# A change to a kernel

A Trainium2 kernel in raw Bass. Each change is traced through the code before it is run; then its result is given, and at the end why.

## The inputs

From the reference program:

~~~python
kernel_name = 'mk_gps_d1_gnn_r8_49f28c'
~~~

The reference program's inputs, by name, type and shape:

~~~text
x: float32 [1250, 512]
src: int32 [40000]
dst: int32 [40000]
L0_gnn_W1: float32 [512, 1024]
L0_gnn_att_src1: float32 [8, 128]
L0_gnn_att_dst1: float32 [8, 128]
L0_gnn_b1: float32 [1024]
L0_gnn_W2: float32 [1024, 512]
L0_gnn_att_src2: float32 [8, 64]
L0_gnn_att_dst2: float32 [8, 64]
L0_gnn_b2: float32 [512]
L0_mix_w_qkv: float32 [512, 1536]
L0_mix_ln_gamma: float32 [512]
L0_mix_ln_beta: float32 [512]
L0_mix_w_out: float32 [512, 512]
L0_mix_b_out: float32 [512]
L0_ffn_router_w: float32 [64, 512]
L0_ffn_w1: float32 [256, 512]
L0_ffn_b1: float32 [256]
L0_ffn_w2: float32 [512, 256]
L0_ffn_b2: float32 [512]
~~~

## The kernel

This version passes the check below. Parts that the changes do not touch are left out, as marked.

~~~python
from contextlib import ExitStack
import concourse.bass as bass
from concourse import mybir
F32 = mybir.dt.float32
BF16 = mybir.dt.bfloat16
I32 = mybir.dt.int32
I16 = mybir.dt.int16
U16 = mybir.dt.uint16
U32 = mybir.dt.uint32
ALU = mybir.AluOpType
ACT = mybir.ActivationFunctionType
AX = mybir.AxisListType.X
R = 125
BANK = 512
# ... lines 15 to 20 left out
class Semaphores:
    def __init__(self, nc):
        self.nc, self.held, self.old = nc, [], []
    def new(self, name):
# ... lines 25 to 29 left out
        for sem in sems:
# ... lines 31 to 41 left out
        self.N, self.D = x.shape
        self.T = self.N // R
        self.E = src.shape[0]
        self.ET = self.E // R
        self.H, self.C1 = att.shape
        self.C2 = att2.shape[1]
# ... lines 48 to 56 left out
class Chain:
    def __init__(self, engine, sem, base=0):
        self.engine, self.sem, self.base, self.n = engine, sem, base, 0
    def at(self, base):
        self.base, self.n = base, 0
    def __call__(self, instruction):
        self.n += 1
        instruction.then_inc(self.sem, 1)
        self.engine.wait_ge(self.sem, self.base + self.n)
# ... lines 66 to 76 left out
class Counting:
    G, BASE = 2, 16
    W = 28
    BEFORE = 13
    NB = 10
    TOFF = 2048
    def __init__(self, s, ctx, nc):
# ... lines 84 to 88 left out
        def sb(name, shape, dt=F32):
            return ctx.enter_context(nc.sbuf_tensor(name, shape, dt))
# ... lines 91 to 121 left out
def project(nc, s, cnt, src, dst, x, w1, wqkv, att_src1, att_dst1, w2, att_src2, att_dst2, arena, arena2, WQKV, QK, V, CT, ident,
            identb, adcol, w2att, h1_dram, rows_dram):
    T, KC, H, D, C1, C2, HC, N, ET = s.T, s.KC, s.H, s.D, s.C1, s.C2, s.HC, s.N, s.ET
    G, DIG, BASE, W, NB = cnt.G, cnt.DIG, cnt.BASE, cnt.W, cnt.NB
# ... lines 126 to 136 left out
    with ExitStack() as ctx:
        def sb(name, shape, dt=F32):
            return ctx.enter_context(nc.sbuf_tensor(name, shape, dt))
        def ps(name, shape, dt=F32):
            return ctx.enter_context(nc.psum_tensor(name, shape, dt))
        def sem(name):
            return s.sems.new(name)
        xs = [sb(f"x_in{i}", [R, D]) for i in range(2)]
        xn = [sb(f"xn{i}", [R, D]) for i in range(2)]
        pieces = []
        def part(of, at, p, n):
# ... lines 148 to 163 left out
        rows = part(arena2, 7 * HC2, 2 * H, N)
        att1, watt = sb("att1_T", [128, 2 * H]), sb("w1_att", [128, KC, 2 * H])
        stat, mv = sb("ln_stat", [R, 2, 6]), sb("ln_mean_var", [R, 2, 2])
        rstd, var_eps, scratch = (sb(f"ln_{n}", [R, 2]) for n in ("rstd", "var_eps", "scratch"))
# ... lines 168 to 185 left out
        xn_ready, xT_done, xT_out, qk_done, qk_out, h1_done, h1_out, v_done, v_out = (sem(n) for n in (
# ... lines 187 to 261 left out
        def _(dve):
# ... lines 263 to 274 left out
            def normalise(u):
                if u:
                    dve.wait_ge(root_done, u)
                else:
                    root_guess(dve, link, rstd[:, :], var_eps[:, :], mv[:, :, 1])
                    newton(dve, link, rstd[:, :], var_eps[:, :], scratch[:, :])
                for i in range(2):
                    if u:
                        dve.wait_ge(xT_done, 2 * u - 1 + i)
                    dve.tensor_scalar(xn[i][:, :], xs[i][:, :], mv[:, i, 0:1], rstd[:, i:i + 1], ALU.subtract, ALU.mult)\
                       .then_inc(xn_ready, 1)
                dve.wait_ge(xn_ready, 2 * u + 2)
# ... lines 287 to 384 left out
        def _(act):
# ... lines 386 to 393 left out
            def keep_xT(t):
                u, i = divmod(t, 2)
                act.wait_ge(xT_done, t + 1)
                if u >= 2:
                    act.wait_ge(row_done, u - 1)
                act.activation(xT[u % 2][:, :, i * R:(i + 1) * R], (p_v if t == 1 else p_xT)[:, 0:KC * R].rearrange("p (k r) -> p k r", k=KC),
                               ACT.Copy).then_inc(xT_out, 1)
# ... lines 401 to 422 left out
            def keep_counts(a):
                act.wait_ge(unpacked_ready, a + 1)
                act.activation(CT[:, :, a * P2:(a + 1) * P2], unpacked.rearrange("p g j c -> p (g j) c"), ACT.Copy,
                               accum_out=cnt.found[:, a:a + 1]).then_inc(counts_out, 1)
# ... lines 427 to 461 left out
        def _(pe):
            def turn(t):
                pe.wait_ge(xn_ready, t + 1)
                if t > 1:
                    pe.wait_ge(xT_out, t)
                to = p_v if t == 1 else p_xT
                for k in range(KC):
                    last = pe.transpose(to[:, k * R:(k + 1) * R], xn[t % 2][:, k * 128:(k + 1) * 128], ident[0:R, 0:R])
                last.then_inc(xT_done, 1)
# ... lines 471 to 586 left out
def general_path(nc, s, cnt, CT):
    T, ET, N = s.T, s.ET, s.N
    COLS = [(k * 4 * R, min(4 * R, (T - 4 * k) * R)) for k in range(3)]
    flag = cnt.wrong_i[0:1, 0:1]
    with ExitStack() as ctx:
        def sb(name, shape, dt=F32):
            return ctx.enter_context(nc.sbuf_tensor(name, shape, dt))
        sem = s.sems.new
# ... lines 595 to 600 left out
        onehot, used, done, out, key_ready, begun, iotas, pool_chain = (sem(f"general_{n}") for n in (
# ... lines 602 to 657 left out
def attend(nc, s, x, gamma, beta, w_out, b_out, QK, V, CT, weights, arena, ident, identb, rows_dram, mask_dram, oT_dram, wc_dram,
           x_bias_dram, h1_dram, pair0, peaks, adcol, as8, as2, shift_dram, shift_rows, rstd, var_eps, scratch, last_heads, opened):
    T, KC, H, D, N = s.T, s.KC, s.H, s.D, s.N
    M = 2 * D // 128
    C = D // H
    PAIRS = H // 2
# ... lines 664 to 669 left out
    RING = 4
    HALF = T // 2
# ... lines 672 to 679 left out
    with ExitStack() as ctx:
        def sb(name, shape, dt=F32):
            return ctx.enter_context(nc.sbuf_tensor(name, shape, dt))
        def ps(name, shape, dt=F32):
            return ctx.enter_context(nc.psum_tensor(name, shape, dt))
        sem = s.sems.new
# ... lines 686 to 688 left out
        bias = weights[0:R, at_w:at_w + D]
# ... lines 690 to 693 left out
        last = L[:, H:H + 2, :].rearrange("p a n -> p (a n)").bitcast(BF16)
        cb = last[:, 0:N].rearrange("p (t r) -> p t r", t=T)
        mk = [last[:, N:2 * N], last[:, 2 * N:3 * N]]
        junk = [last[:, 3 * N:4 * N], sb("see_1_junk", [R, N], BF16)[:, :]]
        gcol, bcol = sb("mix_gamma", [128, KC]), sb("mix_beta", [128, KC])
        mean_m, one_row = sb("mix_mean", [128, 128]), sb("one_row", [1, R])
        at = [sb(f"relu_scores{i}", [R, 2, 2, P2]) for i in range(RING)]
        oT = [sb(f"mix_heads_T{i}", [128, PAIRS, P2]) for i in range(2)]
        bcolb = oT[1][:, :, 0:R]
        stat, mv = sb("mix_stat", [R, 6]), sb("mix_mv", [R, 2])
# ... lines 704 to 706 left out
        rows, tiny, minus_big = shift_rows[1][0:2 * H, 0, :], *(small[:, i:i + 1] for i in range(2))
        p_s = [ps(f"p_scores{i}", [R, BANK]) for i in range(4)]
        p_o = [ps(f"p_heads{i}", [128, BANK]) for i in range(2)]
# ... lines 710 to 721 left out
        see_done, seen, tiny_ready, logs_ready, cols_ready, shift_rows_done, shift_rows_out, shift_stored, shift_chain = (sem(n) for n in (
# ... lines 723 to 807 left out
        def _(act):
# ... lines 809 to 817 left out
            def mask_part(t, half):
# ... lines 819 to 824 left out
                act.activation(mk[t % 2][:, half * HALF * R:(half + 1) * HALF * R].rearrange("p (t r) -> p t r", r=R),
                               p_mb[:, 0:HALF * RS].rearrange("p (t r) -> p t r", r=RS)[:, :, 0:R], ACT.Identity, scale=BIG,
                               bias=minus_big[:, 0:1]).then_inc(mask_ready if half else mask_half, 1)
# ... lines 828 to 850 left out
            for j in opened.WEIGHTS:
                act.wait_ge(first_added[j], 1)
                act.activation(QK[j][0:R, :], QK[j][0:R, :], ACT.Exp, bias=as2[:, j, 0:1]).then_inc(first_weights, 1)
            act.wait_ge(first_weights, len(opened.WEIGHTS))
        @block.vector
        def _(dve):
            mix, count = Chain(dve, mix_chain), Chain(dve, count_chain)
# ... lines 858 to 862 left out
            def keep_bias():
                dve.wait_ge(bias_done, 1)
                dve.tensor_copy(bias, p_y[0:R, :]).then_inc(bias_out, 1)
            def stats(t):
                dve.wait_ge(back_done, t + 1)
                mix(dve.bn_stats(stat[:, :], p_y[0:R, :]))
                dve.sem_inc(stats_read, 1)
                mix(dve.bn_aggr(mv[:, :], stat[:, :]))
                root_guess(dve, mix, rstd[:, t:t + 1], var_eps[:, t:t + 1], mv[:, 1:2])
                dve.sem_inc(guess_ready, 1)
            def self_loops(t):
                own = CT[:, t, t * R:(t + 1) * R]
# ... lines 875 to 879 left out
            def see(t, h):
# ... lines 881 to 887 left out
                dve.sem_inc(turns, 1)
                dve.tensor_tensor_reduce(out=junk[n % 2], in0=a_src[:, h, :], in1=mk[t % 2], scale=1.0, scalar=-3.0e38, op0=ALU.add,
                                         op1=ALU.max, accum_out=peaks[:, t, h:h + 1]).then_inc(see_done, 1)
            def shift_columns():
# ... lines 892 to 897 left out
                dve.sem_inc(cols_ready, 1)
                dve.tensor_scalar(as8[0:R, :, :], a, 1.0 - SLOPE, None, ALU.mult)
                link(dve.tensor_scalar(as2[:, :, :], a, SLOPE, None, ALU.mult))
            def shift_part(k):
                t0, t1 = SHIFTS[k]
                dve.wait_ge(shift_rows_done, k + 1)
                dve.tensor_copy(rows[:, t0 * R:t1 * R], p_m[0:2 * H, 0:(t1 - t0) * R]).then_inc(shift_rows_out, 1)
            def scale_log(t):
                dve.wait_ge(logs_ready, t + 1)
                count(dve.scalar_tensor_tensor(L[:, t, :], L[:, t, :], BIG, L[:, t, :], ALU.mult, ALU.min))
                dve.sem_inc(logs_scaled, 1)
# ... lines 909 to 913 left out
            def first_log_counts(j):
                dve.wait_ge(first_made[j], 1)
                dve.tensor_tensor(QK[j][0:R, :], QK[j][0:R, :], L[:, j, :], ALU.add).then_inc(first_added[j], 1)
# ... lines 917 to 950 left out
            dve.sem_inc(seen, 1)
# ... lines 952 to 957 left out
            dve.tensor_copy(oT[(STEPS - 1) % 2][:, PAIRS - 1, :], p_o[q % 2][:, 0:P2]).then_inc(o_out, 1)
            dve.wait_ge(o_out, q + 1)
        @block.tensor
        def _(pe):
# ... lines 962 to 994 left out
            def heads_back(t):
                step, i = divmod(t, 2)
                pe.wait_ge(o_out, PAIRS * (step + 1))
# ... lines 998 to 1050 left out
def gat_sums(nc, s, layer, C, haug, result_of, as8, as2, shift_dram, logs, p, rows, first=None, ffn=None):
    T, N, H = s.T, s.N, s.H
    PAIRS = H // 2
    W = C + 1
    BOTH = 2 * W <= BANK // 3
    OW = 2 * W if BOTH else W
    PB = BANK // OW
    NB = -(-T // PB)
# ... lines 1059 to 1063 left out
    with ExitStack() as ctx:
        def sb(name, shape, dt=F32):
            return ctx.enter_context(nc.sbuf_tensor(f"{name}_{layer}", shape, dt))
        def sem(name):
            return s.sems.new(f"{name}_{layer}")
        total, inv = sb("total", [R, T]), sb("inv_total", [R, T])
        p_o = [[ctx.enter_context(nc.psum_tensor(f"p_sums{i}{b}_{layer}", [128, BANK], F32)) for b in range(NB)] for i in range(2)]
# ... lines 1071 to 1073 left out
        exponents_ready, logits, weights, used, inv_ready, sums_out, evac_chain = (sem(n) for n in (
            "exponents_ready", "logits_ready", "weights_ready", "weights_used", "inv_total_ready", "sums_out",
            "evac_chain"))
        s.sems.begin_at(T, used)
        s.sems.begin_at(2 * T, sums_out)
# ... lines 1079 to 1084 left out
            EARLY = opened.BY_DMA
        else:
            READY, EARLY = 0, ()
# ... lines 1088 to 1093 stand in the diff
        s.sems.clear_old()
        block = ctx.enter_context(nc.Block())
        @block.sync
        def _(sp):
            def load(h, i):
                sp.dma_start(rows[i].rearrange("p q n -> p (q n)"), shift_dram[ds(h, 1), :].to_broadcast([128, 2 * N]))\
                  .then_inc(rows_loaded[i], 16)
            if first:
                by_rows(sp, h1_loaded, haug[:, 1, :, :].rearrange("p t w -> p (t w)"), h1_dram[1].rearrange("r t w -> r (t w)"))
                for u in range(1, PAIRS):
                    sp.wait_ge(exponents_ready, (2 * u - 1) * T)
                    load(2 * u, 0)
                    if u + 1 < PAIRS:
                        sp.wait_ge(h1_loaded, 32 * u)
                        if u + 2 == PAIRS:
# ... lines 1109 to 1115 left out
            else:
# ... lines 1117 to 1127 left out
                sp.dma_start(f.gnn_bias[:, :], gnn_bias[None, :].to_broadcast([R, s.D])).then_inc(last_loaded, 16)
                sp.dma_start(f.b2b[:, :], ffn_b2[None, :].to_broadcast([R, s.D])).then_inc(last_loaded, 16)
                with nc.allow_non_contiguous_dma(reason="one short vector, once"):
                    sp.dma_start(f.b1c[:, :], ffn_b1.rearrange("(f p) -> p f", p=128)).then_inc(last_loaded, 16)
                sp.wait_ge(last_loaded, 32 * T + 48)
        @block.vector
        def _(dve):
            link = Chain(dve, evac_chain)
            LINKS = NB
            def exponents(u, i, j, made=1):
# ... lines 1138 to 1141 left out
                dve.scalar_tensor_tensor(p[j], rows[i][:, 0, :], as8[:, j, ds(h, 1)], rows[i][:, 1, :], ALU.add, ALU.max)\
                   .then_inc(exponents_ready, made)
            def plus_log_count(h, j):
                dve.wait_ge(exponents_ready, h * T + j + 1)
                dve.tensor_tensor(p[j][0:R, :], p[j][0:R, :], logs[0:R, j, :], ALU.add).then_inc(logits, 1)
            def inverse_totals(h, i):
                link.at(h * LINKS)
                own = i * W if BOTH else 0
                dve.wait_ge(used, (h + 2) * T)
                dve.wait_ge(sums_out, (h + 2) * T)
                for b, (d0, d1) in enumerate(banks):
                    sums = p_o[i][b][0:R, 0:(d1 - d0) * OW].rearrange("p (d w) -> p d w", w=OW)[:, :, own:own + W]
# ... lines 1154 to 1159 stand in the diff
                    for j in range(T):
                        if first and i == 0 and READY and j + LA in opened.MADE:
                            pass
# ... lines 1163 to 1170 left out
            if READY:
                dve.sem_inc(exponents_ready, READY)
                dve.sem_inc(logits, len(opened.ADDED))
            for j in range(READY, LA):
                exponents(0, 0, j, 1 + (READY > 0 and j + 1 in opened.MADE))
            pair(0, first=True)
# ... lines 1177 to 1183 stand in the diff
                for i in range(2):
                    for j in BY_DMA:
                        if first and i == 0 and j in EARLY:
                            continue
                        pool.wait_ge(exponents_ready, (2 * u + i) * T + j + 1)
                        pool.sem_inc(turns, 1)
                        pool.dma_start(p[j], logs[:, j, :], accum_op=ALU.add).then_inc(added[j], 16)
            if READY:
                pair(0, first=True)
            with pool.Fori(1 if READY else 0, PAIRS) as u:
                pair(u)
        @block.scalar
        def _(act):
            def exp(h, j, first=False):
                if j in EARLY:
                    if not first:
                        act.wait_ge(added[j], 16 * h)
                elif j in BY_DMA:
                    act.wait_ge(added[j], 16 * (h + 1))
                else:
                    act.wait_ge(logits, h * NV + BY_VECTOR.index(j) + 1)
                act.activation(p[j][0:R, :], p[j][0:R, :], ACT.Exp, bias=as2[:, j, ds(h, 1)]).then_inc(weights, 1)
            def result(u, i, d):
                own = i * W if BOTH else 0
                b, at = d // PB, d % PB * OW + own
                act.wait_ge(inv_ready, 2 * u + i + 1)
                act.activation(result_of(u, i, d), p_o[i][b][0:R, at:at + C], ACT.Copy, scale=inv[:, d:d + 1]).then_inc(sums_out, 1)
            def pair(u, first=False):
                for i in range(2):
                    for j in range(T):
                        if not (first and i == 0 and READY and j in opened.WEIGHTS):
                            exp(2 * u + i, j, first and i == 0)
# ... lines 1216 to 1218 left out
            if ffn:
                for n, to in enumerate(f.kept):
                    act.wait_ge(turned, n + 1)
                    b = p_o[n // NB][n % NB][0:128, :] if n else p_o[0][0][0:128, 0:to.shape[1]]
                    act.activation(to, b if n in (0, 3, 4) else b.rearrange("p (k c) -> p k c", c=128), ACT.Copy).then_inc(turned_out, 1)
                for b in range(NB - 1):
                    act.wait_ge(late_done, b + 1)
                    t0, t1 = 4 * b, min(4 * b + 4, T)
                    act.activation(late_rows[:, t0 * R:t1 * R], p_o[1][b + 1][0:2 * LOT, 0:(t1 - t0) * R], ACT.Copy).then_inc(late_out, 1)
            if READY:
                act.sem_inc(weights, len(opened.WEIGHTS))
# ... lines 1230 to 1236 stand in the diff
        def _(pe):
            def head(u, i, values_of):
                h = 2 * u + i
                pe.wait_ge(sums_out, (h + 1) * T)
                for j in range(T):
                    pe.wait_ge(weights, h * T + j + 1)
                    own = 0 if BOTH else i * W
                    values = values_of(u, j, slice(own, own + OW))
                    for d in range(T):
                        last = pe.matmul(p_o[i][d // PB][0:R, d % PB * OW:(d % PB + 1) * OW], p[j][0:R, d * R:(d + 1) * R], values,
                                         start=j == 0 and d % PB == 0, stop=j == T - 1 and (d % PB == PB - 1 or d == T - 1))
                    last.then_inc(used, 1)
            def kept(u, j, part):
                return haug[:, ds(u, 1), j, part].rearrange("p a w -> p (a w)")
# ... lines 1251 to 1257 left out
            else:
                for n, turn in enumerate(f.turns):
                    for k, (_, raw, w) in enumerate(turn):
                        K = raw.shape[0]
# ... lines 1262 to 1276 left out
def second_layer(nc, s, h1, b1, w2att, rows_dram, masks, mask_dram, peaks, spare, w2_sb, hT, haug, f, router_w, ffn_w1, ffn_w2, heads_dram,
                 wc_dram, mix_dram, heads_room, y_room, room, rows_room, rstd, var_eps, scratch, adcol, as8, as2, cols, z, nm, ident,
                 shift_dram, shift_rows):
    T, H, N, C1, C2, K, D = s.T, s.H, s.N, s.C1, s.C2, s.HC // 128, s.D
    D2 = H * C2
    KC = s.KC
    LOT = H // 2
    RING = 3
# ... lines 1285 to 1287 left out
    SIDES, HALF_ROW = 2, 64
# ... lines 1289 to 1292 left out
    with ExitStack() as ctx:
        def sb(name, shape, dt=F32):
            return ctx.enter_context(nc.sbuf_tensor(name, shape, dt))
        def ps(name, shape):
            return ctx.enter_context(nc.psum_tensor(name, shape, F32))
        sem = s.sems.new
        junk = [sb(f"see_2_junk{i}", [R, N], BF16) for i in range(2)]
        WC = sb("mix_w_centred", [128, KC, D])
        sb("end_of_h1", [R, H1_TAIL])
        b1c, stat, mv = sb("b1_columns", [128, K]), sb("late_mix_stat", [R, 2, 6]), sb("late_mix_mean_var", [R, 2, 2])
        rows, a_src = spare[0][0:2 * H, :], spare
# ... lines 1304 to 1326 left out
        x_added, y_stored = ([sem(f"second_{n}{i}") for i in range(RING)] for n in ("x_added", "mix_stored"))
# ... lines 1328 to 1330 left out
        def _(sp):
            def load(h):
# ... lines 1333 to 1338 left out
                sp.dma_start(a_src[h % 2], rows_dram[h:h + 1, :].to_broadcast([128, N])).then_inc(src_loaded[h % 2], 16)
# ... lines 1340 to 1345 left out
            def store(t):
                sp.wait_ge(x_added[t % RING], 16 * (t // RING + 1))
# ... lines 1348 to 1360 left out
            sp.dma_start(rows_dram, rows[0:H, :]).then_inc(stored, 16)
# ... lines 1362 to 1375 left out
            for i in range(RING):
                sp.wait_ge(y_stored[i], 32 * len(range(i, T, RING)))
            sp.dma_start(shift_rows[0].rearrange("p q n -> p (q n)"), shift_dram[0:1, :].to_broadcast([128, 2 * N])).then_inc(rows_loaded, 16)
# ... lines 1379 to 1386 left out
        def _(pool):
            pool.wait_ge(T_done, K)
            pool.memset(columns[:, :, :, :, C2:C2 + 1], 1.0).then_inc(ones_ready, 1)
            pool.wait_ge(guess_ready, 1)
            newton(pool, Chain(pool, root_chain), rstd[:, T - 2:T], var_eps[:, T - 2:T], scratch[:, T - 2:T])
            pool.sem_inc(roots_ready, 1)
            for t in range(T):
                pool.wait_ge(y_out, t + 1)
                pool.dma_start(y[t % RING], mix_dram[t * R:(t + 1) * R, :], accum_op=ALU.add).then_inc(x_added[t % RING], 16)
            pool.wait_ge(ones_ready, 1)
        @block.scalar
        def _(act):
# ... lines 1399 to 1402 left out
            def keep_product(t):
                act.wait_ge(y_done, t + 1)
                if t >= RING:
                    act.wait_ge(y_stored[t % RING], 32 * (t // RING))
                if t == T - 2:
                    act.wait_ge(roots_ready, 1)
                act.activation(y[t % RING], p_y[t % 2], ACT.Copy, scale=rstd[:, t:t + 1]).then_inc(y_out, 1)
            act.wait_ge(loaded, 16)
            for k in range(K):
# ... lines 1412 to 1414 left out
                act.activation(hT[k][:, c2:c2 + w2], p_t[k % 2][2][:, 0:w2], ACT.Relu, bias=b1c[:, k:k + 1]).then_inc(T_act, 1)
            for b, (c0, w) in enumerate(CB):
                act.wait_ge(row_done, b + 1)
                act.activation(rows[:, c0:c0 + w], p_a[b][HALF_ROW:HALF_ROW + 2 * H, 0:w], ACT.Copy).then_inc(part_out, 1)
# ... lines 1419 to 1430 left out
        def _(dve):
# ... lines 1432 to 1436 left out
            def late_stats():
# ... lines 1438 to 1443 left out
                dve.sem_inc(guess_ready, 1)
            def score_rows(b):
# ... lines 1446 to 1448 left out
                dve.tensor_tensor(rows[:, c0:c0 + w], rows[:, c0:c0 + w], p_a[b][0:2 * H, 0:w], ALU.add).then_inc(row_out, 1)
            def see(h, t):
# ... lines 1451 to 1458 left out
                dve.sem_inc(turns, 1)
                dve.tensor_tensor_reduce(out=junk[n % 2][:, :], in0=row, in1=masks[t], scale=1.0,
                                         scalar=-3.0e38, op0=ALU.add, op1=ALU.max, accum_out=peaks[:, t, h:h + 1]).then_inc(seen, 1)
# ... lines 1462 to 1468 left out
            for h in range(H):
# ... lines 1470 to 1475 left out
                if h % LOT == LOT - 1:
# ... lines 1477 to 1482 left out
                    dve.sem_inc(cols_ready, 1)
        @block.tensor
        def _(pe):
            def product(t):
                step, i = divmod(t, 2)
                if t == 0:
                    pe.wait_ge(wc_loaded, 16)
                    pe.wait_ge(guess_ready, 1)
                if i == 0:
                    pe.wait_ge(oT_loaded[step % 2], 16 * (step // 2 + 1))
                if t >= 2:
                    pe.wait_ge(y_out, t - 1)
                for k in range(KC):
                    last = pe.matmul(p_y[t % 2], oT[step % 2][:, k, i * R:(i + 1) * R], WC[:, k, :], start=k == 0, stop=k == KC - 1)
                last.then_inc(y_done, 1)
            def turn(k):
                if k >= 2:
                    pe.wait_ge(T_act, k - 1)
                    pe.wait_ge(T_vec, k - 1)
                for t in range(T):
                    at = k % 2 * (C1 + 1)
                    last = pe.transpose(p_t[k % 2][t // 4][:, t % 4 * R:(t % 4 + 1) * R], h1[:, k // 2, t, at:at + C1], ident[0:R, 0:R])
                last.then_inc(T_done, 1)
# ... lines 1506 to 1511 left out
            def score_rows(b):
                c0, w = CB[b]
                for k in range(K):
                    at = k % SIDES * HALF_ROW
# ... lines 1516 to 1549 left out
def lot_rows(pe, p_r, cols, h0, h1, ident, banks, done):
    lot = h1 - h0
    for b, (t0, t1) in enumerate(banks):
        for t in range(t0, t1):
            last = pe.transpose(p_r[b][0:2 * lot, (t - t0) * R:(t - t0 + 1) * R], cols[:, t, h0:h1, :].rearrange("p h q -> p (h q)"),
                                ident[0:R, 0:R])
        last.then_inc(done, 1)
class FfnTiles:
    def __init__(self, s, raw, spare):
        D, KC, NE, F = s.D, s.KC, s.NE, s.F
# ... lines 1560 to 1563 left out
        self.w2_raw = raw[:, self.KF * D:self.KF * D + KC * F].rearrange("p (k n) -> p k n", k=KC)
    def transposed(self, s, sb, mix_room):
        D, KC, NE, F, KF = s.D, s.KC, s.NE, s.F, self.KF
# ... lines 1567 to 1572 stand in the diff
                         for f in range(KF)]
                      + [[(self.w2T[:, f, k * 128:(k + 1) * 128], self.w2_raw[:, k, f * 128:(f + 1) * 128], 128) for k in range(KC)]
                         for f in range(KF)])
        self.kept = ([self.rT[:, :, :].rearrange("p k e -> p (k e)")]
                     + [self.w1T[:, :, f * 128:(f + 1) * 128] for f in range(KF)]
                     + [self.w2T[:, f, :] for f in range(KF)])
def residual_and_ffn(nc, s, x1, f, ident, arena, work, out):
    T, D, KC, N, NE, F = s.T, s.D, s.KC, s.N, s.NE, s.F
# ... lines 1581 to 1588 stand in the diff
            return ctx.enter_context(nc.sbuf_tensor(f"ffn_{name}", shape, dt))
        def ps(name, shape, dt=F32):
            return ctx.enter_context(nc.psum_tensor(f"p_ffn_{name}", shape, dt))
        def sem(name):
            return s.sems.new(f"ffn_{name}")
        xT = arena[:, 0:KC * N].rearrange("p (k n) -> p k n", k=KC)
        hT = arena[:, KC * N:(KC + KF) * N].rearrange("p (f n) -> p f n", f=KF)
        at = (KC + KF) * N
# ... lines 1597 to 1606 stand in the diff
        iota_i, iota_e = sb("iota_i", [R, NE], I32), sb("iota_e", [R, NE])
        upper, onesb = sb("earlier", [R, R], BF16), sb("ones_bf16", [R, R], BF16)
        zero, zero_ready = sb("zero_rows", [R, BANK], BF16), sem("zero_ready")
        p_x = [ps(f"x{i}", [128, BANK]) for i in range(2)]
        p_l = ps("logits", [128, BANK])
        p_h = [ps(f"h{i}", [128, BANK]) for i in range(5)]
        def h_bank(g, k):
# ... lines 1614 to 1622 stand in the diff
        stored = [sem(f"stored{i}") for i in range(RING)]
        s.sems.clear_old()
        block = ctx.enter_context(nc.Block())
        @block.sync
        def _(sp):
            for t in range(T):
                sp.wait_ge(fin_ready, t + 1)
                by_rows(sp, stored[t % RING], out[t * R:(t + 1) * R, :], fin[t % RING])
            for i in range(RING):
                sp.wait_ge(stored[i], 32 * len(range(i, T, RING)))
        @block.gpsimd
        def _(pool):
            link = Chain(pool, pool_chain)
            pool.memset(zero[:, :], 0.0).then_inc(zero_ready, 1)
            link(pool.iota(iota_i[:, :], [[1, NE]], base=0, channel_multiplier=0))
            link(pool.tensor_copy(iota_e[:, :], iota_i[:, :]))
            link(pool.memset(onesb[:, :], 1.0))
# ... lines 1640 to 1646 stand in the diff
        @block.tensor
        def _(pe):
            def turn(t):
                pe.wait_ge(xn_ready, t + 1)
# ... lines 1651 to 1657 stand in the diff
                pe.wait_ge(xT_out, t1)
                if g:
                    pe.wait_ge(logits_out, g)
                for t in range(t0, t1):
                    for k in range(KC):
                        last = pe.matmul(p_l[0:R, (t - t0) * NE:(t - t0 + 1) * NE], xT[:, k, t * R:(t + 1) * R], f.rT[:, k, :],
                                         start=t == t0 and k == 0, stop=t == t1 - 1 and k == KC - 1)
                last.then_inc(l_done, 1)
            def hidden(g, m):
                t0, t1 = GROUPS[g]
# ... lines 1668 to 1672 left out
            def product(t):
                if t >= RING:
                    pe.wait_ge(y_out, t - RING + 1)
                pe.wait_ge(h_out, 1 if t == 0 else 2 if t < RING - 1 else NG)
                for m in range(KF):
                    last = pe.matmul(p_h[t % RING][0:R, :], hT[:, m, t * R:(t + 1) * R], f.w2T[:, m, :], start=m == 0, stop=m == KF - 1)
                last.then_inc(y_done, 1)
            def positions():
                pe.wait_ge(consts, 1)
                pe.wait_ge(chosen, 2)
                pe.wait_ge(xT_out, T)
                for b, (t0, t1) in enumerate(((0, 8), (8, T))):
                    to = p_x[b][0:R, 0:(t1 - t0) * NE].rearrange("p (t n) -> p t n", n=NE)
                    pe.matmul(to, upper[:, :], selb[:, t0:t1, :], start=True, stop=False, skip_group_check=True)
                    for e in range(t1 - 1):
                        first = max(e + 1, t0)
                        last = pe.matmul(to[:, first - t0:t1 - t0, :], onesb[:, :],
                                         selb[:, e, None, :].to_broadcast([R, t1 - first, NE]), start=False, stop=e == t1 - 2,
                                         skip_group_check=True)
                last.then_inc(pos_done, 1)
            def keep_warm(times):
                for _ in range(times):
                    pe.matmul(p_h[4][0:R, :], zero[:, 0:R], zero[:, :], start=True, stop=True)
            pe.wait_ge(zero_ready, 1)
            keep_warm(WARM_UP)
            for t in range(*GROUPS[0]):
                turn(t)
# ... lines 1700 to 1749 stand in the diff
                act.activation(logits[:, t0:t1, :].rearrange("p t n -> p (t n)"), p_l[0:R, 0:(t1 - t0) * NE], ACT.Copy)\
                   .then_inc(logits_out, 1)
            def gelu(g):
                t0, t1 = GROUPS[g]
                act.wait_ge(h_done, g + 1)
# ... lines 1755 to 1804 stand in the diff
                link(last)
                link(dve.tensor_scalar(neg_top[:, t0:t1], best[:, t0:t1, 0], -1.0, None, ALU.mult))
                dve.sem_inc(top_ready, 1)
# ... lines 1808 to 1811 left out
                which = iota_e[:, None, :].to_broadcast([R, t1 - t0, NE])
                dve.tensor_tensor(sel[:, t0:t1, :], which, best_f[:, t0:t1, 0:1].to_broadcast([R, t1 - t0, NE]), ALU.is_equal)
                link(dve.tensor_tensor(one[:, t0:t1, :], which, best_f[:, t0:t1, 1:2].to_broadcast([R, t1 - t0, NE]), ALU.is_equal))
                link(dve.tensor_tensor(selb[:, t0:t1, :], sel[:, t0:t1, :], one[:, t0:t1, :], ALU.add))
                dve.sem_inc(chosen, 1)
            def plus_bias(t):
                dve.wait_ge(y_done, t + 1)
                if t >= RING:
                    dve.wait_ge(fin_ready, t - RING + 1)
                dve.tensor_tensor(yb[t % RING], p_h[t % RING][0:R, :], f.b2b[:, :], ALU.add).then_inc(y_out, 1)
            def result(t):
                dve.wait_ge(y_out, t + 1)
                dve.wait_ge(x1_ready, t + 1)
                if t >= RING:
# ... lines 1826 to 1843 stand in the diff
                                                float(CAP), probs[:, t0:t1, :].rearrange("p t n -> p (t n)"), ALU.is_lt, ALU.mult)
# ... lines 1845 to 1853 stand in the diff
               a["L0_ffn_router_w"], a["L0_ffn_w1"])
    N, D, T, H = s.N, s.D, s.T, s.H
    def scratch(name, shape, dt=F32):
        return nc.dram_tensor(name, shape, dt, kind="Internal").ap()
    rows1, rows2 = scratch("a_src1_rows", [H, N]), scratch("a_src2_rows", [H, N])
    mask, mix = scratch("mask", [N, N], BF16), scratch("x_plus_mix", [N, D])
    W1A, W2A = s.C1 + 1, s.C2 + 1
    h1_dram = scratch("h1_rows", [H // 2, R, T, 2 * W1A])
    shift_rows = scratch("shift_rows", [H, 2 * N])
    heads_dram, wc_dram = scratch("mix_heads", [T // 2, 128, s.KC, 2 * R]), scratch("mix_w", [128, s.KC, D])
    with ExitStack() as ctx:
        def sb(name, shape, dt=F32):
            return ctx.enter_context(nc.sbuf_tensor(name, shape, dt))
        ident, identb = sb("ident", [128, 128]), sb("ident_bf16", [128, 128], BF16)
# ... lines 1868 to 1871 left out
        x1 = weights[0:R, 0:T * D].rearrange("p (t n) -> p t n", t=T)
        counts_work = sb("counts_then_work", [128, T * N // 2])
        CT = counts_work[0:R, :].bitcast(U16).rearrange("p (t n) -> p t n", t=T)
        peaks = sb("largest_a_src", [R, T, H])
        mix_rstd, mix_var_eps, mix_scratch = (sb(f"mix_{n}", [R, T]) for n in ("rstd", "var_eps", "scratch"))
        pair0 = weights[0:R, 0:T * 2 * W1A].rearrange("p (t w) -> p t w", t=T)
        as8, as2 = sb("a_src_times_rest", [128, T, H]), sb("a_src_times_slope", [R, T, H])
        with nc.sbuf_tensor("weights_then_logs", [128, T * N], F32) as arena, \
                nc.sbuf_tensor("weights_then_shift_rows", [128, 4 * N], F32) as arena2, \
                nc.sbuf_tensor("work", [128, T // 2 * N], F32) as work:
            logs = arena[:, :].rearrange("p (t n) -> p t n", t=T)
            rows = [arena2[:, i * 2 * N:(i + 1) * 2 * N].rearrange("p (q n) -> p q n", q=2) for i in range(2)]
            HALF = T // 2
            tiles = [work[:, j * N:(j + 1) * N] for j in range(HALF)] + [counts_work[:, j * N:(j + 1) * N] for j in range(HALF)]
# ... lines 1886 to 1900 left out
            with nc.sbuf_tensor("masks_then_mix_rows", [128, T * D], F32) as masks_mix:
                hT, spare = tiles[0:s.HC // 128], tiles[s.HC // 128:]
                masks = [masks_mix[0:R, :].bitcast(BF16)[:, t * N:(t + 1) * N] for t in range(T - 2)]
                with nc.sbuf_tensor("h1", [R, H // 2, T, 2 * W1A], F32) as h1:
                    gat_sums(nc, s, 1, s.C1, h1,
                             lambda u, i, d: h1[:, ds(u, 1), d, i * W1A:i * W1A + s.C1].rearrange("p a c -> p (a c)"),
                             as8, as2, shift_rows, logs, tiles, rows, (h1_dram, pair0, a["L0_gnn_W2"], w2_sb, last_heads, opened))
                s.sems.start_over()
                with nc.sbuf_tensor("h2", [R, H // 2, T, 2 * W2A], F32) as h2, ExitStack() as late:
                    def late_sb(name, shape, dt=F32):
                        return late.enter_context(nc.sbuf_tensor(name, shape, dt))
                    cols, z, nm = late_sb("shift_columns_2", [R, T, H, 2]), late_sb("peak_score_2", [R, T, H]), late_sb("neg_max_2", [R, T, H])
                    f = FfnTiles(s, arena2[:, 2 * N:4 * N], weights[:, T * D:])
                    with nc.sbuf_tensor("last_masks", [R, 2, N], BF16) as last_masks:
                        second_layer(nc, s, h1, a["L0_gnn_b1"], w2att, rows2, masks + [last_masks[:, i, :] for i in range(2)], mask, peaks, spare,
                                     w2_sb, hT, h2, f, a["L0_ffn_router_w"], a["L0_ffn_w1"], a["L0_ffn_w2"], heads_dram, wc_dram, mix,
                                     weights[:, s.HC // 128 * D:s.HC // 128 * D + s.KC * 2 * R], weights[0:R, T * D + D:T * D + 2 * D],
                                     arena2[:, 0:2 * N], arena2[:, 2 * N:3 * N], mix_rstd, mix_var_eps, mix_scratch, adcol2, as8, as2, cols, z, nm,
# ... lines 1919 to 1924 stand in the diff
                    residual_and_ffn(nc, s, x1, f, ident, arena, work, out)
_INS = ["x", "src", "dst", "L0_gnn_W1", "L0_gnn_att_src1", "L0_gnn_att_dst1", "L0_gnn_b1", "L0_gnn_W2",
        "L0_gnn_att_src2", "L0_gnn_att_dst2", "L0_gnn_b2", "L0_mix_w_qkv", "L0_mix_ln_gamma", "L0_mix_ln_beta",
# ... lines 1928 to 1941 left out
~~~

## The check

Each version is built for the chip and then run in the instruction-level simulator with its race detector on. The run must end, and the outputs must be finite and agree with the reference within bounds. A version can fail by a data race, a semaphore race, a deadlock, NaN or inf, wrong values, a read of memory that it has not written, or a refusal by the build. The simulator fills memory that was never written with NaN and refuses most reads of bytes that still belong to an earlier tile.

## Change 1, to the kernel above

~~~diff
--- before.py
+++ after.py
@@ -1088,6 +1088,7 @@
             mix_dram, gnn_bias, ffn_b1, ffn_b2, f, ident, cols = ffn
             late_rows = sb("late_shift_rows", [H, N])
             LOT = H // 2
+            early_chain = sem("early_rows_chain")
             turned, turned_out, last_loaded, late_done, late_out, late_stored = (sem(n) for n in (
                 "ffn_weights_turned", "ffn_weights_out", "x_plus_mix_loaded", "late_rows_done", "late_rows_out", "late_rows_stored"))
             s.sems.begin_at(16, rows_loaded[0])
@@ -1154,6 +1155,21 @@
                     link(dve.tensor_scalar(total[:, d0:d1], sums[:, :, C], 1e-16, None, ALU.add))
                 dve.reciprocal(inv[:, :], total[:, :]).then_inc(inv_ready, 1)
                 assert link.n == LINKS
+            def rows_without_last_head():
+                part = slice(0, f.early)
+                done = Chain(dve, early_chain)
+                dve.wait_ge(last_loaded, 32 * T + 48)
+                for d in range(T):
+                    dve.wait_ge(sums_out, H * T + d + 1)
+                    last = dve.tensor_tensor_reduce(out=f.x1[:, d, part], in0=f.x1[:, d, part], in1=f.gnn_bias[:, part], scale=1.0,
+                                                    scalar=-3.0e38, op0=ALU.add, op1=ALU.max, accum_out=f.peaks[:, 0, d:d + 1])
+                done(last)
+                for d in range(T):
+                    last = dve.tensor_tensor(f.mix[:, d, part], f.mix[:, d, part], f.x1[:, d, part], ALU.add)
+                done(last)
+                for d in range(T):
+                    last = dve.bn_stats(f.stat[:, d, 0, :], f.mix[:, d, part])
+                done(last)
             def pair(u, first=False, last=False):
                 for i in range(2):
                     h = 2 * u + i
@@ -1177,7 +1193,14 @@
             with dve.Fori(1, PAIRS - 1) as u:
                 pair(u)
             pair(PAIRS - 1, last=True)
+            if ffn:
+                rows_without_last_head()
             inverse_totals(H - 1, 1)
+            own = W if BOTH else 0
+            dve.wait_ge(inv_ready, H)
+            for d in range(2 * PB, T):
+                b, at = d // PB, d % PB * OW + own
+                dve.tensor_scalar(result_of(PAIRS - 1, 1, d), p_o[1][b][0:R, at:at + C], inv[:, d:d + 1], None, ALU.mult).then_inc(sums_out, 1)
         @block.gpsimd
         def _(pool):
             def pair(u, first=False):
@@ -1230,7 +1253,7 @@
             pair(0, first=True)
             with act.Fori(1, PAIRS) as u:
                 pair(u)
-            for d in range(T):
+            for d in range(2 * PB):
                 result(PAIRS - 1, 1, d)
             act.wait_ge(sums_out, (H + 2) * T)
         @block.tensor
@@ -1567,6 +1590,8 @@
         self.rT, self.w1T, self.w2T = sb("router_T", [128, KC, NE]), sb("ffn_w1_T", [128, KC, F]), sb("ffn_w2_T", [128, KF, D])
         self.b1c, self.b2b = sb("ffn_b1", [128, KF]), sb("ffn_b2", [R, D])
         self.gnn_bias = sb("gnn_bias_rows", [R, D])
+        self.stat, self.peaks = sb("last_stat", [R, s.T, 2, 6]), sb("last_peaks", [R, 2, s.T])
+        self.early = (s.H - 1) * s.C2
         self.mix = mix_room.rearrange("p (t n) -> p t n", t=s.T)
         self.turns = ([[(self.rT[:, k, :], self.r_raw[:, k * 128:(k + 1) * 128], NE) for k in range(KC)]]
                       + [[(self.w1T[:, k, f * 128:(f + 1) * 128], self.w1_raw[:, f, k * 128:(k + 1) * 128], 128) for k in range(KC)]
@@ -1581,8 +1606,9 @@
     KF = F // 128
     GROUPS = ((0, T - 8), (T - 8, T - 4), (T - 4, T))
     NG = len(GROUPS)
+    LOTS = (GROUPS[0], (T - 8, T))
     RING = 4
-    WARM_UP, BETWEEN = 20, 16
+    WARM_UP = 10
     mix = f.mix
     with ExitStack() as ctx:
         def sb(name, shape, dt=F32):
@@ -1597,10 +1623,11 @@
         logits, probs, sel, one = (arena[0:R, at + i * T * NE:at + (i + 1) * T * NE].rearrange("p (t n) -> p t n", t=T) for i in range(4))
         selb = arena[0:R, at + 4 * T * NE:at + 4 * T * NE + T * NE // 2].bitcast(BF16).rearrange("p (t n) -> p t n", t=T)
         rows = [work[0:R, i * D:(i + 1) * D] for i in range(2 * RING + 3)]
-        yb, fin, xn, junk = rows[0:RING], rows[RING:2 * RING], rows[2 * RING:2 * RING + 2], rows[2 * RING + 2]
+        yb, fin, junk = rows[0:RING], rows[RING:2 * RING], rows[2 * RING + 2]
+        xn = fin
         ls_peak, ls_neg, ls_sums, ls_logs = (sb(f"log_softmax_{n}", [R, T]) for n in ("peak", "neg_peak", "sums", "logs"))
-        stat, mv = sb("stat", [R, T, 6]), sb("mean_var", [R, T, 2])
-        rstd, var_eps, scratch, shift = (sb(n, [R, T]) for n in ("rstd", "var_eps", "scratch", "shift"))
+        mv = sb("mean_var", [R, T, 2])
+        rstd, var_eps, scratch = (sb(n, [R, T]) for n in ("rstd", "var_eps", "scratch"))
         neg_top, total, inv, gate = (sb(n, [R, T]) for n in ("neg_top", "total", "inv_total", "gate"))
         best, best_i = sb("best", [R, T, 8]), sb("best_index", [R, T, 8], U32)
         best_f = sb("best_index_f", [R, T, 2])
@@ -1614,9 +1641,9 @@
             t0, t1 = GROUPS[g]
             w = (t1 - t0) * R
             return p_h[2 * g - 1 + k][:, 0:w] if g else p_h[0][:, k * w:(k + 1) * w]
-        (neg_ready, exps_done, logs_ready, root_ready, xn_ready, xT_done, xT_out, l_done, logits_out,
+        (neg_ready, exps_done, logs_ready, lse_ready, xn_ready, xT_done, xT_out, l_done, logits_out,
          h_done, h_out, top_ready, probs_ready, chosen, pos_done, y_done, y_out, fin_ready, consts, x1_ready, chain, pool_chain) = (
-            sem(n) for n in ("neg_peak_ready", "exps_done", "logs_ready", "root_ready", "xn_ready", "xT_done", "xT_out",
+            sem(n) for n in ("neg_peak_ready", "exps_done", "logs_ready", "log_sum_exp_ready", "xn_ready", "xT_done", "xT_out",
                              "logits_done", "logits_out", "h_done", "h_out", "top_ready", "probs_ready",
                              "chosen_ready", "positions_done", "y_done", "y_out", "result_ready", "constants_ready", "x1_ready",
                              "vec_chain", "pool_chain"))
@@ -1640,7 +1667,7 @@
             link(pool.affine_select(out=upper[:, :], in_=onesb[:, :], compare_op=ALU.is_gt, fill=0.0, base=0,
                                     pattern=[[1, R]], channel_multiplier=-1))
             pool.sem_inc(consts, 1)
-            pool.wait_ge(logs_ready, 1)
+            pool.wait_ge(lse_ready, 1)
             pool.wait_ge(xn_ready, T)
             for t in range(T):
                 pool.tensor_scalar(mix[:, t, :], mix[:, t, :], ls_logs[:, t:t + 1], None, ALU.subtract).then_inc(x1_ready, 1)
@@ -1651,7 +1678,7 @@
                 if t >= 2:
                     pe.wait_ge(xT_out, t - 1)
                 for k in range(KC):
-                    last = pe.transpose(p_x[t % 2][:, k * R:(k + 1) * R], xn[t % 2][:, k * 128:(k + 1) * 128], ident[0:R, 0:R])
+                    last = pe.transpose(p_x[t % 2][:, k * R:(k + 1) * R], xn[t % RING][:, k * 128:(k + 1) * 128], ident[0:R, 0:R])
                 last.then_inc(xT_done, 1)
             def router(g):
                 t0, t1 = GROUPS[g]
@@ -1700,50 +1727,30 @@
             router(0)
             for m in range(KF):
                 hidden(0, m)
-            keep_warm(BETWEEN)
-            for t in range(*GROUPS[1]):
-                turn(t)
-            router(1)
-            t0, t1 = GROUPS[2]
+            for g in range(1, NG):
+                for t in range(*GROUPS[g]):
+                    turn(t)
+                router(g)
             for m in range(KF):
                 hidden(1, m)
-                for t in range(t0 + 2 * m, t0 + 2 * m + 2):
-                    turn(t)
-            router(2)
+            positions()
             for m in range(KF):
                 hidden(2, m)
-            for t in range(RING):
-                product(t)
-            positions()
-            for t in range(RING, T):
+            for t in range(T):
                 product(t)
         @block.scalar
         def _(act):
-            def exps(g):
-                t0, t1 = GROUPS[g]
-                act.wait_ge(neg_ready, g + 1)
-                for t in range(t0, t1):
-                    if t:
-                        act.wait_ge(exps_done, t)
-                    act.activation(junk, x1[:, t, :], ACT.Exp, bias=ls_neg[:, t:t + 1], accum_out=ls_sums[:, t:t + 1])\
-                       .then_inc(exps_done, 1)
-            def normalise(t):
-                if t >= 2:
-                    act.wait_ge(xT_done, t - 1)
-                act.activation(xn[t % 2], mix[:, t, :], ACT.Identity, scale=rstd[:, t:t + 1], bias=shift[:, t:t + 1])\
-                   .then_inc(xn_ready, 1)
+            def exp(t):
+                if t in (LOTS[0][0], LOTS[1][0]):
+                    act.wait_ge(neg_ready, 1 if t < LOTS[1][0] else 2)
+                if t:
+                    act.wait_ge(exps_done, t)
+                act.activation(junk, x1[:, t, :], ACT.Exp, bias=ls_neg[:, t:t + 1], accum_out=ls_sums[:, t:t + 1])\
+                   .then_inc(exps_done, 1)
             def keep_xT(t):
                 act.wait_ge(xT_done, t + 1)
                 act.activation(xT[:, :, t * R:(t + 1) * R], p_x[t % 2][:, 0:KC * R].rearrange("p (k r) -> p k r", k=KC), ACT.Copy)\
                    .then_inc(xT_out, 1)
-            def tiles(g):
-                t0, t1 = GROUPS[g]
-                act.wait_ge(root_ready, g + 1)
-                normalise(t0)
-                for t in range(t0, t1):
-                    if t + 1 < t1:
-                        normalise(t + 1)
-                    keep_xT(t)
             def keep_logits(g):
                 t0, t1 = GROUPS[g]
                 act.wait_ge(l_done, g + 1)
@@ -1755,50 +1762,50 @@
                 for m in range(KF):
                     last = act.activation(hT[:, m, t0 * R:t1 * R], h_bank(g, m), ACT.Gelu, bias=f.b1c[:, m:m + 1])
                 last.then_inc(h_out, 1)
-            exps(0)
-            tiles(0)
-            exps(1)
-            keep_logits(0)
-            tiles(1)
-            exps(2)
-            act.wait_ge(exps_done, T)
-            act.activation(ls_logs[:, :], ls_sums[:, :], ACT.Ln).then_inc(logs_ready, 1)
-            keep_logits(1)
-            tiles(2)
-            gelu(0)
-            gelu(1)
-            keep_logits(2)
-            gelu(2)
-            for b, (t0, t1) in enumerate(((0, T - 4), (T - 4, T))):
+            def probabilities(b, t0, t1):
                 act.wait_ge(top_ready, b + 1)
                 for t in range(t0, t1):
                     last = act.activation(probs[:, t, :], logits[:, t, :], ACT.Exp, bias=neg_top[:, t:t + 1],
                                           accum_out=total[:, t:t + 1])
                 last.then_inc(probs_ready, 1)
+            for g, (t0, t1) in enumerate(GROUPS):
+                for t in range(t0, t1):
+                    keep_xT(t)
+                for t in range(t0, t1):
+                    exp(t)
+                keep_logits(g)
+            probabilities(0, 0, T - 4)
+            probabilities(1, T - 4, T)
+            act.wait_ge(exps_done, T)
+            act.activation(ls_logs[:, :], ls_sums[:, :], ACT.Ln).then_inc(logs_ready, 1)
+            for g in range(NG):
+                gelu(g)
         @block.vector
         def _(dve):
             link = Chain(dve, chain)
             def stats(g):
-                t0, t1 = GROUPS[g]
+                t0, t1 = LOTS[g]
+                w = t1 - t0
+                own = slice(f.early, D)
+                new, both = x1[:, t0:t1, own], mix[:, t0:t1, own]
+                link(dve.tensor_tensor(new, new, f.gnn_bias[:, None, own].to_broadcast([R, w, D - f.early]), ALU.add))
+                dve.tensor_reduce(f.peaks[:, 1, t0:t1], new, AX, ALU.max)
+                link(dve.tensor_tensor(both, both, new, ALU.add))
+                dve.tensor_tensor(ls_peak[:, t0:t1], f.peaks[:, 0, t0:t1], f.peaks[:, 1, t0:t1], ALU.max)
                 for t in range(t0, t1):
-                    last = dve.tensor_tensor_reduce(out=x1[:, t, :], in0=x1[:, t, :], in1=f.gnn_bias[:, :], scale=1.0, scalar=-3.0e38,
-                                                    op0=ALU.add, op1=ALU.max, accum_out=ls_peak[:, t:t + 1])
+                    last = dve.bn_stats(f.stat[:, t, 1, :], mix[:, t, own])
+                link(last)
+                for t in range(t0, t1):
+                    last = dve.bn_aggr(mv[:, t, :], f.stat[:, t, :, :])
                 link(last)
                 link(dve.tensor_scalar(ls_neg[:, t0:t1], ls_peak[:, t0:t1], -1.0, None, ALU.mult))
                 dve.sem_inc(neg_ready, 1)
-                for t in range(t0, t1):
-                    last = dve.scalar_tensor_tensor(mix[:, t, :], x1[:, t, :], ls_neg[:, t:t + 1], mix[:, t, :], ALU.add, ALU.add)
-                link(last)
-                for t in range(t0, t1):
-                    last = dve.bn_stats(stat[:, t, :], mix[:, t, :])
-                link(last)
-                for t in range(t0, t1):
-                    last = dve.bn_aggr(mv[:, t, :], stat[:, t, :])
-                link(last)
                 root_guess(dve, link, rstd[:, t0:t1], var_eps[:, t0:t1], mv[:, t0:t1, 1])
                 newton(dve, link, rstd[:, t0:t1], var_eps[:, t0:t1], scratch[:, t0:t1])
-                link(dve.scalar_tensor_tensor(shift[:, t0:t1], mv[:, t0:t1, 0], -1.0, rstd[:, t0:t1], ALU.mult, ALU.mult))
-                dve.sem_inc(root_ready, 1)
+            def normalise(t):
+                if t >= RING:
+                    dve.wait_ge(xT_done, t - RING + 1)
+                dve.tensor_scalar(xn[t % RING], mix[:, t, :], mv[:, t, 0:1], rstd[:, t:t + 1], ALU.subtract, ALU.mult).then_inc(xn_ready, 1)
             def choose(t0, t1):
                 for t in range(t0, t1):
                     last = dve.max(best[:, t, :], logits[:, t, :])
@@ -1826,18 +1833,21 @@
                     dve.wait_ge(stored[t % RING], 32 * (t // RING))
                 dve.scalar_tensor_tensor(fin[t % RING], yb[t % RING], gate[:, t:t + 1], mix[:, t, :], ALU.mult, ALU.add)\
                    .then_inc(fin_ready, 1)
-            for g in range(NG):
+            for g in range(len(LOTS)):
                 stats(g)
+                for t in range(*LOTS[g]):
+                    normalise(t)
             dve.wait_ge(consts, 1)
             dve.wait_ge(logits_out, 2)
             choose(0, T - 4)
             dve.wait_ge(logits_out, NG)
             choose(T - 4, T)
+            dve.wait_ge(logs_ready, 1)
+            link(dve.tensor_tensor(ls_logs[:, :], ls_logs[:, :], ls_peak[:, :], ALU.add))
+            dve.sem_inc(lse_ready, 1)
             dve.wait_ge(probs_ready, 2)
             link(dve.tensor_tensor(probs[:, :, :], probs[:, :, :], selb[:, :, :], ALU.mult))
             link(dve.reciprocal(inv[:, :], total[:, :]))
-            for t in range(3):
-                plus_bias(t)
             dve.wait_ge(pos_done, 1)
             for b, (t0, t1) in enumerate(((0, 8), (8, T))):
                 last = dve.scalar_tensor_tensor(probs[:, t0:t1, :].rearrange("p t n -> p (t n)"), p_x[b][0:R, 0:(t1 - t0) * NE],
@@ -1845,9 +1855,10 @@
             link(last)
             link(dve.tensor_reduce(gate[:, :], probs[:, :, :], AX, ALU.add))
             link(dve.tensor_tensor(gate[:, :], gate[:, :], inv[:, :], ALU.mult))
+            plus_bias(0)
             for t in range(T):
-                if t + 3 < T:
-                    plus_bias(t + 3)
+                if t + 1 < T:
+                    plus_bias(t + 1)
                 result(t)
 def gps_layer(nc, a, out):
     s = Shapes(nc, a["x"], a["src"], a["L0_gnn_W1"], a["L0_gnn_att_src1"], a["L0_gnn_att_src2"], a["L0_mix_w_out"],
@@ -1919,6 +1930,7 @@
                                      ident, shift_rows, rows)
                     s.sems.start_over()
                     f.transposed(s, late_sb, masks_mix[0:R, :])
+                    f.x1 = x1
                     gat_sums(nc, s, 2, s.C2, h2,
                              lambda u, i, d: x1[:, d:d + 1, ds((2 * u + i) * s.C2, s.C2)].rearrange("p a c -> p (a c)"),
                              as8, as2, shift_rows, logs, tiles, rows, None, (mix, a["L0_gnn_b2"], a["L0_ffn_b1"], a["L0_ffn_b2"], f, ident, cols))
~~~

### Trace

1. Hunks in order.
 - `gat_sums` allocates semaphore `early_chain` in the ffn branch.
 - New DVE helper `rows_without_last_head`: `f.x1`, `f.mix`, `f.gnn_bias`, `f.peaks`, `f.stat`, with waits on `last_loaded` and `sums_out`.
 - DVE tail calls it when `ffn`, then does `inverse_totals(H - 1, 1)`, then results d from `2 * PB` to T-1, incrementing `sums_out`.
 - ACT tail keeps d below `2 * PB`.
 - `FfnTiles` gains `stat`, `peaks`, `early`. `f.x1` is set before layer 2.
 - `residual_and_ffn`: `LOTS`, `WARM_UP`, `xn = fin`; `stat` and `shift` removed; `root_ready` becomes `lse_ready`; Pool waits `lse_ready`.
 - PE order of turns, routers, hidden, positions and products; ACT order; DVE `stats`, `normalise` and the tail.

2. Sizes. `f.kept` indices (0,3,4) give KF = 2. `h_bank` puts two pieces of (T-8)*125 columns in one 512 bank, which admits T = 10. `p_h[...][0:R, :]` holds D = 512 and KC = 4. The late banks of 4 tiles need NB-1 = 3, so NB = 4 and PB = 3. The numbers fit H = 8, C2 = 64, `early` = 448, GROUPS (0,2),(2,6),(6,10) and LOTS (0,2),(2,10).

3. Can mixed increments of `sums_out` satisfy a wait wrongly? The base is 2T = 20. Head 6 raises it from 80 to 90, ACT only. The helper waits `H * T + d + 1`: 81 for d=0, 85 for d=4, 90 for d=9, which are exactly the head 6 results. `inverse_totals(7, 1)` waits 90, and PE's last head waits 80. Only after `inv_ready` reaches 8 do ACT (6 increments) and DVE (4) both count. The one printed wait over that range is ACT's `(H + 2) * T` = 100, needing all ten. No subset meets it.

4. Do the two readers collide in PSUM? ACT reads d = 0..5, banks 0 and 1 of `p_o[1]`; DVE reads d = 6,7,8 in bank 2 and d = 9 in bank 3. The Trainium skill's PSUM page makes a collision a matter of the same bank and quadrant, so these are apart. PE has finished: `used` was waited to (H+1)*T, its base T plus H heads. DVE's own reads of the totals precede the `inv_ready` increment in its strict FIFO. `inv` is read after `wait_ge(inv_ready, H)`, eight increments for eight heads. Layer 1 has the same split by PB with its own W and `own`; its destination is a static slice of `h1`, and ACT's final wait covers the DVE writes.

5. Helper operands. Does it touch columns ACT still writes? Head 7 writes 448:512 of `x1`; the helper uses 0:448. Head 6 tile d is ordered by the wait of step 3. `f.mix` and `f.gnn_bias` are filled by SP DMAs; `last_loaded` at 32T+48 is the count SP itself takes as full, so no partial completion is trusted. Stages are separated by `done(last)`, a completion wait on the last of an in-order queue: x1 before the mix add, the mix add before `bn_stats`. Could DVE hang, needing its own inverse for head 6? The only inverse call outside the pairs is for head 7, so head 6's belongs in the preceding pair; that line is left out.

6. New tiles: `f.peaks[:, 0, :]` and `f.stat[:, :, 0, :]` are written for all ten d by the helper; the halves indexed 1 are written in `stats` before their reads. `early` is set in `transposed`, and `f.x1` is assigned before `gat_sums`. The growth is 480 + 80 bytes per partition, less 280 later; h2 at 20,800 bytes stands where h1 took 41,280, so no sum is needed.

7. Values. Does `bn_aggr` weigh 448 and 64 elements? `bn_stats` writes six numbers per chunk and the aggregate takes `[R, 2, 6]`. The Trainium skill does not say how counts enter; if they are ignored the mean would be off. The six-number record has room for a count with each mean and second moment, and nothing printed contradicts a weighted merge. This remains a small risk. Elsewhere mix is now x1+mix without the peak, which a mean subtraction does not notice in LN; `ls_logs` becomes log-sum plus `ls_peak`, and Pool subtracts both. The algebra agrees.

8. `stats` on DVE: bias add linked; `tensor_reduce` of peaks precedes the linked mix add, so `ls_peak` reads finished bytes; `bn_stats` last is linked, then `bn_aggr` linked, then `ls_neg` linked before `neg_ready`. ACT waits 1 at t=0 and 2 at t=2. The newton chain ends linked, since the old code read `rstd` directly after it.

9. `xn` aliases `fin`, four slots. t=4 waits `xT_done` 1 (tile 0 turned), t=9 waits 6 (tile 5). PE reads `xn[t % RING]`. The first `fin` write follows `logits_out` 3, hence all turns. Pool's change of mix waits `xn_ready` 10 and `lse_ready`, and ACT's exp reads x1, not mix.

10. Is there a cycle? PE: turns 0,1, router 0, hidden 0, turns 2..5, router 1, turns 6..9, router 2. ACT: copies 0,1, exps, logits 0, copies 2..5, and so on; router 1 waits logits 1 and router 2 waits logits 2, both earlier in ACT's list than the copy of the product they gate. DVE finishes normalise 9 with `xT_done` 6, then chooses after logits 2 and 3. ACT's `probabilities` need top 1 and 2, then Ln, then gelus. Positions need chosen 2, not a gelu. Hidden 2's left-out lines could wait on a gelu, which ACT reaches without PE's hidden 2. DVE waits `logs_ready`, `probs_ready`, `pos_done`, all reachable.

11. Banks and tail. Positions write `p_x` after `xT_out` 10; nothing writes it later. Product 0 takes `p_h[0]` after `h_out` 1, products 1 and 2 after 2, product 3 after 3; products 4 to 9 wait `y_out` 1 to 6. At t=3 DVE does `plus_bias(4)` with `fin_ready` 1, already given; the last trip skips plus_bias and does result 9. Product 4 needs `y_out` 1 from `plus_bias(0)`, which of the products needs only product 0. No circle.

12. Weighing: no ordering fault or hang appears. The riskiest new access is the DVE read and in-place rewrite of `x1[:, d, 0:448]` while ACT still produces the last head; `dve.wait_ge(sums_out, H * T + d + 1)` closes it. The residue is the unequal-count aggregate and unprinted waits. The forecast is a pass.

Verdict before the run: it passes the check (chance of passing: 82 in 100).

### Result

The version passed the check. It also gave the right result on a Trainium2 chip.

## Why change 1 passed

A near version failed with a data race:

~~~text
PsumBankConflict: PSUM bank conflict (core 0): Activation READ(p_sums10_1) and the earlier DVE READ(p_sums10_1) both use PSUM bank 4, partitions 0-31, and nothing orders them: the earlier instruction is DVE instruction #666 and engine Activation is only synchronized with DVE instructions through #665.
[cut]
~~~

From that version to this one:

~~~diff
--- before.py
+++ after.py
@@ -1199,5 +1199,5 @@
             own = W if BOTH else 0
             dve.wait_ge(inv_ready, H)
-            for d in range(1, T, 2):
+            for d in range(2 * PB, T):
                 b, at = d // PB, d % PB * OW + own
                 dve.tensor_scalar(result_of(PAIRS - 1, 1, d), p_o[1][b][0:R, at:at + C], inv[:, d:d + 1], None, ALU.mult).then_inc(sums_out, 1)
@@ -1254,5 +1254,5 @@
             with act.Fori(1, PAIRS) as u:
                 pair(u)
-            for d in range(0, T, 2):
+            for d in range(2 * PB):
                 result(PAIRS - 1, 1, d)
             act.wait_ge(sums_out, (H + 2) * T)
~~~

The change lets DVE and ACT evacuate the last head at the same time, both released by `inv_ready` reaching 8, with nothing ordering one against the other. The deciding rule is in the message and in the Trainium skill's PSUM page: two engines may not use one bank and quadrant together, even when both only read.

With `PB` = 3, bank b of `p_o[1]` holds tiles 3b to 3b+2. `for d in range(2 * PB):` gives ACT d = 0 to 5, banks 0 and 1. `for d in range(2 * PB, T):` gives DVE d = 6 to 9, banks 2 and 3. No bank is shared. DVE's earlier reads of the totals in all four banks come before the reciprocal that raises `inv_ready`, on which ACT waits.

The near version split by parity: DVE took `range(1, T, 2)` and ACT `range(0, T, 2)`. Tiles 0, 1 and 2 share bank 0, so both engines read it. The message names `p_sums10_1`, which is i = 1, b = 0, layer 1. DVE #666 is likely the d = 1 result and #665 the reciprocal.

`sums_out` stays sound: it starts the last evacuation at 90, and 6 ACT plus 4 DVE increments make the awaited 100.

The trace in hindsight. Step 4 decided it: it put ACT on banks 0 and 1, DVE on banks 2 and 3, and ordered the totals reads before `inv_ready`. Step 3's 80, 90 and 100 recount correctly. Step 12 ranked the early rewrite of `x1` as the riskiest access, while the near version broke on the bank split. Step 5 rests on the left-out `pair` lines for head 6's inverse, step 8 on an unprinted `newton`, step 10 on left-out lines of `hidden`. Step 6 inferred the space from h1 and h2 without a total; the pass settles that it fits. Step 7 guessed how `bn_aggr` weighs chunks of 448 and 64; the runs show the outputs within bounds in the simulator and right on the chip.

To carry over. When a PSUM evacuation is divided between ACT and DVE with no order between them, map each tile index to its bank and check that no bank and quadrant falls to both engines, reads included.
